# A change to a kernel

A Trainium2 kernel in raw Bass. Each change is traced through the code before it is run; then its result is given, and at the end why.

## The inputs

The reference program's inputs, by name, type and shape:

~~~text
x: float32 [32, 128, 256]
ctx_1024: float32 [32, 128, 256]
mask_BxS2_ik0: int32 [32, 128]
g_xattn: float32 [2]
g_ffn: float32 [2]
L0_xattn_W_Q: float32 [256, 256]
L0_xattn_b_Q: float32 [256]
L0_xattn_W_K: float32 [256, 256]
L0_xattn_b_K: float32 [256]
L0_xattn_W_V: float32 [256, 256]
L0_xattn_b_V: float32 [256]
L0_xattn_W_O: float32 [256, 256]
L0_xattn_b_O: float32 [256]
L0_ffn_router_w: float32 [256, 8]
L0_ffn_router_b: float32 [8]
L0_ffn_W1: float32 [8, 256, 1024]
L0_ffn_b1: float32 [8, 1024]
L0_ffn_W2: float32 [8, 1024, 256]
L0_ffn_b2: float32 [8, 256]
L1_xattn_Wq: float32 [256, 256]
L1_xattn_Wk: float32 [256, 256]
L1_xattn_Wv: float32 [256, 256]
L1_ffn_router_w: float32 [8, 256]
L1_ffn_w_gate: float32 [8, 512, 256]
L1_ffn_w_up: float32 [8, 512, 256]
L1_ffn_w_down: float32 [8, 256, 512]
~~~

## The kernel

This version passes the check below. Parts that the changes do not touch are left out, as marked.

~~~python
from contextlib import ExitStack
import numpy as np
import concourse.bass as bass
from concourse import mybir
F32 = mybir.dt.float32
F32R = mybir.dt.float32r
I32 = mybir.dt.int32
U32 = mybir.dt.uint32
ACT = mybir.ActivationFunctionType
ALU = mybir.AluOpType
AX = mybir.AxisListType
B, S, D, NH, DK = 32, 128, 256, 16, 16
T = B * S
E = 8
F0, F1 = 1024, 512
G = 4
NG = B // G
TS = 256
REG = T + TS
NT = (2 * T - E) // TS + E
ROW = D + 2
W0N = 2 * F0 + 8 * D + 8
W1N = 2 * 2 * F1 + 4 * D
EPS = 1e-5
JIT = 0.02
MAGIC = 0x5F3759DF
NEG_L, NEG_R = 320000.0, 3125.0
NPB, NPT = 3, 3
SHIFT = ((0, 0, 0, 0), (0, 0, 0, 0))
C_ID, C_UT, C_ONE, C_CAUS = 0, 128, 256, 384
C_IOTA = 512
C_REG = C_IOTA + 32
C_LT = C_REG + 32
C_TILE = C_LT + 64
C_TOK = C_TILE + NT - E
C_PAD = C_TOK + 2 * B
NC_ = C_PAD + ROW
def constants():
# ... lines 39 to 44 left out
    c[:, C_IOTA:C_IOTA + 32] = np.tile(np.arange(E), G)
    c[:, C_REG:C_REG + 32] = np.tile(np.arange(E) * REG, G)
# ... lines 47 to 55 left out
    def __init__(self, sem=None, val=None):
        self.sem, self.val, self.used = sem, val, False
class Queue:
    def __init__(self, sem):
        self.sem, self.ops = sem, []
    def __call__(self, fn, *waits):
        tok = Tok(self.sem)
        self.add(fn, waits, tok)
        return tok
    def dma(self, fn, done, *waits):
        tok = done.next()
        self.add(fn, waits, tok)
        return tok
    def add(self, fn, waits, tok):
        flat = []
        for w in waits:
            flat += [x for x in w if x is not None] if isinstance(w, (list, tuple)) else ([] if w is None else [w])
        for w in flat:
            w.used = True
        self.ops.append((fn, flat, tok))
    def number(self):
        n = 0
        for _, _, tok in self.ops:
            if tok.sem is self.sem and tok.used:
                n += 1
                tok.val = n
# ... lines 82 to 98 left out
    def __init__(self, sem):
        self.sem, self.n = sem, 0
    def next(self):
        self.n += 16
        return Tok(self.sem, self.n)
class Ring:
    def __init__(self, bufs):
        self.bufs, self.last, self.i = bufs, [[] for _ in bufs], -1
    def take(self):
        self.i = (self.i + 1) % len(self.bufs)
        was = self.last[self.i]
        self.last[self.i] = []
        return self.bufs[self.i], was, self.last[self.i]
def program(nc, A):
    ctx = ExitStack()
    with ctx:
        def sb(name, shape, dt=F32):
            return ctx.enter_context(nc.sbuf_tensor(name, shape, dt))
        def sem(name):
            return ctx.enter_context(nc.semaphore(name))
        def done(name):
            return Done(sem(name))
        xs_d = nc.dram_tensor("xs_scr", (E * REG, ROW), F32, kind="Internal").ap()
        ys_d = nc.dram_tensor("ys_scr", (2 * T, D), F32, kind="Internal").ap()
        xs1_d = nc.dram_tensor("xs1_scr", (E * REG, ROW), F32, kind="Internal").ap()
        ys1_d = nc.dram_tensor("ys1_scr", (2 * T, D), F32, kind="Internal").ap()
        cst = sb("cst", [128, NC_])
        X = sb("X", [128, B, D])
        KXR = sb("KXR", [128, 2 * 4096], F32R)
        PTR = sb("PTR", [128, 4096], F32R)
        VA = sb("VA", [128, 3, 2, NH, 17])
        WR = sb("WR", [128, 4, 2, 2, D], F32R)
        QR = sb("QR", [128, 2, 2, 2, 512], F32R)
# ... lines 132 to 134 left out
        XR = sb("XR", [128, 2, G, ROW])
        OT = sb("OT", [128, 2, 2, 2, 128], F32R)
        U4 = sb("U4", [128, 4 * ROW + 4 * D])
        MK = sb("MK", [128, 2, G, 128], F32R)
        IR = sb("IR", [128, 128], F32R)
# ... lines 140 to 153 left out
        LG = sb("LG", [128, G, E])
# ... lines 155 to 157 left out
        MM = sb("MM", [128, 2, G, E])
        SEL = sb("SEL", [128, G, E])
        rt = sb("rt", [128, 8, G, E])
        PX = sb("PX", [128, G, E])
        PM = sb("PM", [128, 2, G, E])
        PF = sb("PF", [128, 2, G])
        PI = sb("PI", [128, 2, 2, G], I32)
        GA = sb("GA", [128, 2, 2, B])
        CR = sb("CR", [128, B + 1, E])
# ... lines 167 to 173 left out
        KX = KXR[:, :].rearrange("p (r z m h k) -> p r z m h k", r=2, z=2, m=2, h=8)
        KXF = KXR[:, :].bitcast(F32).rearrange("p (r n) -> p r n", r=2)
        XS = QR[:, 0, :, 0, :]
        WH = KXR[:, 0:4096]
        WL = KXR[:, 4096:8192]
        HH = PTR[:, 0:2048].rearrange("p (f n) -> p f n", f=8)
        HL = PTR[:, 2048:4096].rearrange("p (f n) -> p f n", f=8)
        XT = PTR[:, 0:2048].rearrange("p (z t n) -> p z t n", z=2, t=2)
        CT = PTR[:, 2048:4096].rearrange("p (z t n) -> p z t n", z=2, t=2)
        b2s = XR[:, :, :, :].rearrange("p k g d -> p (k g d)")[:, 3 * 2 * D:4 * 2 * D].rearrange("p (r d) -> p r d", r=2)
        WS = XR[:, :, :, :].rearrange("p k g d -> p (k g d)")[:, 0:4 * 2 * D].rearrange("p (w t n) -> p w t n", w=4, t=2)
        KT = U1[:, 0:4096].bitcast(F32R).rearrange("p (r b z m k) -> p r b z m k", r=2, b=G, z=2, m=2)
        LT = U2[:, 0:1024].rearrange("p (t n) -> p t n", t=2)
        XN = U2[:, 1024:2048].rearrange("p (g d) -> p g d", g=G)
        XR2 = U2[:, 2040:4104].rearrange("p (k g d) -> p k g d", k=2, g=G)
        CX = U2[:, 2048:4096].rearrange("p (r t n) -> p r t n", r=2, t=2)
        PB = U3[:, 0:NPB * 512].rearrange("p (r h k) -> p r h k", r=NPB, h=4)
        PT = U3[:, NPB * 512:(NPB + NPT) * 512].rearrange("p (r h k) -> p r h k", r=NPT, h=4)
        MI = U3[:, 3072:3584].bitcast(I32).rearrange("p (g k) -> p g k", g=G)
        MF = U3[:, 3584:4096].rearrange("p (g k) -> p g k", g=G)
        HB = U3[:, 0:4096].rearrange("p (r f n) -> p r f n", r=2, f=8)
        YF = [u[:, i * 2048:(i + 1) * 2048].rearrange("p (k g d) -> p k g d", k=2, g=G) for u in (U1, U2, U3) for i in range(2)]
        YL = U4[:, 0:8 * D].rearrange("p (r k d) -> p r k d", r=4, k=2)
        ON = U4[:, 4 * D:6 * D].rearrange("p (r d) -> p r d", r=2)
        xt = U4[:, 0:4 * ROW].rearrange("p (r a d) -> p r a d", r=2, a=2)
        yo = U4[:, 4 * ROW:4 * ROW + 4 * D].rearrange("p (r a d) -> p r a d", r=2, a=2)
        PS = [ctx.enter_context(nc.psum_tensor(f"ps{i}", [128, 512], F32)) for i in range(8)]
# ... lines 201 to 220 left out
        def load(dst, src, d=d_w):
            tw.append(sp.dma(lambda e: e.dma_start(dst, src), d))
        xin = A["x"].rearrange("b s d -> s b d")
        t_x = {}
        def load_x(g):
            t_x[g] = sp.dma(lambda e: e.dma_start(X[:, g * G:(g + 1) * G, :], xin[:, g * G:(g + 1) * G, :]), d_x)
# ... lines 227 to 245 left out
        def mm(out, lhsT, rhs, first, last):
            return lambda e: e.matmul(out, lhsT, rhs, start=first, stop=last)
        def halves(dst_h, dst_l, src, waits, waits_dst):
            th_ = act(lambda e: e.activation(dst_h, src, ACT.Copy), waits, waits_dst)
            return low(dst_h, dst_l, src, th_)
        def low(dst_h, dst_l, src, t_high, q=dve):
            return q(lambda e: e.tensor_tensor(dst_l, src, dst_h.bitcast(F32), ALU.subtract), t_high)
        def product(o, left, right, first, last, *waits):
            (wh, wl), (xh, xl) = left, right
            pe(mm(o, wh, xh, first, False), *waits)
            pe(mm(o, wh, xl, False, False))
            return pe(mm(o, wl, xh, False, last))
        last = {}
        def users(key):
            return last.setdefault(key, [])
        def fresh(key):
            was = last.get(key, [])
            last[key] = []
            return was
        def rsqrt_start(r, js, t_stats):
            v = rs[:, r, 0, js]
            t0 = dve(lambda e: e.tensor_scalar(v, mv[:, r, js, 1], EPS, None, ALU.add), t_stats, fresh(("rs", r, js.start)))
            t1 = dve(lambda e: e.tensor_scalar(rsi[:, r, 0, js], v.bitcast(I32), 1, None, ALU.arith_shift_right), t0)
            return dve(lambda e: e.tensor_scalar(rsi[:, r, 1, js], rsi[:, r, 0, js], -1.0, float(MAGIC), ALU.mult, ALU.add), t1)
        def rsqrt_steps(r, js, tc, n, q):
            v, y, a, b = (rs[:, r, i, js] for i in range(4))
            for k in n:
                cur = y if k else rsi[:, r, 1, js].bitcast(F32)
                ta = q(lambda e, c=cur: e.tensor_tensor(a, c, c, ALU.mult), tc)
                tb = q(lambda e: e.tensor_tensor(b, a, v, ALU.mult), ta)
                tb = q(lambda e: e.tensor_scalar(b, b, -0.5, 1.5, ALU.mult, ALU.add), tb)
                tc = q(lambda e, c=cur: e.tensor_tensor(y, c, b, ALU.mult), tb)
            return tc
        def attention_phase(L, t_ysc, also):
# ... lines 280 to 293 left out
            def out_bias():
                if L == 1:
                    return
                bank, was, now = misc.take()
                tb = dve(lambda e: e.tensor_copy(ON[:, 0].rearrange("p (t n) -> p t n", t=2), bqk[:, 2, :, None].to_broadcast([128, 2, 128])), t_load)
                for t in range(2):
                    tp = pe(mm(bank[:, 0:D], ON[:, 0, t * 128:(t + 1) * 128], WS[:, 3, t], t == 0, t == 1), tb, was, t_load)
                users("xr").append(tp)
                users(("on", 0)).append(tp)
                t1 = dve(lambda e: e.tensor_tensor(bo[:, :], bo[:, :], bank[:, 0:D], ALU.add), tp)
                now.append(t1)
                t_bo.append(dve(lambda e: e.tensor_scalar(bo[:, :], bo[:, :], th[:, 0:1], None, ALU.mult), t1, t_th))
            put_off = []
            def load_y(b):
                r = b % 2
                stage[("yl", b)] = sp.dma(lambda e: e.dma_start(
                    YL[:, r], ys_d.rearrange("(k b p) d -> p b k d", k=2, p=128)[:, b]), d_yl[r],
                    t_ysc, fresh(("yl", r)))
            def add_y(b):
                r = b % 2
                t1 = (pool if b >= G else dve)(lambda e: e.tensor_tensor(YL[:, r, 0], YL[:, r, 0], YL[:, r, 1], ALU.add), stage[("yl", b)])
                t2 = dve(lambda e: e.tensor_tensor(X[:, b], X[:, b], YL[:, r, 0], ALU.add), t1)
                users(("yl", r)).append(t2)
                t_xup[("in", b)] = t2
            def load_ctx(g):
                r = g % 2
                stage[("ctx", g)] = sp.dma(lambda e: e.dma_start(
                    CX[:, r], A["ctx_t"].rearrange("(t p) n -> p t n", p=128)[:, :, g * 512:(g + 1) * 512]), d_ctx[r], fresh(("cx", r)))
                if L == 1:
                    stage[("mi", g)] = sp.dma(lambda e: e.dma_start(
                        MI[:, :, :], A["mask_BxS2_ik0"][g * G:(g + 1) * G, :].rearrange("b s -> (b s)").partition_broadcast(128)
                        .rearrange("p (b s) -> p b s", b=G)), d_mi, fresh("mi"))
            def stats1(b):
                g, j = b // G, b % G
                t1 = dve(lambda e: e.bn_stats(st6[:, 0, j], X[:, b]), t_x[g] if L == 0 else t_xup[("in", b)], fresh(("st", 0, j)))
                stage[("st1", b)] = dve(lambda e: e.bn_aggr(mv[:, 0, j], st6[:, 0, j]), t1, fresh(("mv", 0, j)))
            def scale1(g):
                stage[("rs1", g)] = rsqrt_start(0, slice(0, G), [stage[("st1", g * G + j)] for j in range(G)])
            def steps1(g, n):
                stage[("rs1", g)] = rsqrt_steps(0, slice(0, G), stage[("rs1", g)], n, pool if g else dve)
            def norm1(g):
                tl_ = []
                wx = fresh("xn")
                for j in range(G):
                    b = g * G + j
                    tl_.append(dve(lambda e, b=b, j=j: e.tensor_scalar(XN[:, j], X[:, b], mv[:, 0, j, 0:1], rs[:, 0, 1, j:j + 1], ALU.subtract, ALU.mult),
                                   stage[("rs1", g)], wx))
                    users(("mv", 0, j)).append(tl_[-1])
                users(("rs", 0, 0)).extend(tl_)
                t_ln1[g] = tl_
            def mask(g):
                if L == 0:
                    return
                r = g % 2
                ta = pool(lambda e: e.tensor_scalar(MF, MI, -NEG_R, NEG_R, ALU.mult, ALU.add), stage[("mi", g)], fresh("mf"))
                users("mi").append(ta)
                ca = cst[:, None, C_CAUS:C_CAUS + 128].to_broadcast([128, G, 128])
                stage[("mk", g)] = dve(lambda e: e.tensor_tensor(MK[:, r], MF, ca, ALU.add), ta, fresh(("mk", r)))
                users("mf").append(stage[("mk", g)])
            def transposed(src, t, waits_src):
                bank, was, now = misc.take()
                for j in range(G):
                    tp = pe(lambda e, j=j: e.transpose(bank[:, j * 128:(j + 1) * 128], src[:, j, t * 128:(t + 1) * 128], ident),
                            waits_src, was, t_load)
                return bank, tp, now
            def prep_t(g, t):
                bank, tp, now = transposed(XN[:, :, :], t, t_ln1[g])
                ta = act(lambda e: e.activation(XT[:, 0, t], bank[:, :], ACT.Copy), tp, fresh("xt"))
                users("xn").append(tp)
                def rest():
                    tl_ = low(XT[:, 0, t], XT[:, 1, t], bank[:, :], ta)
                    now.append(tl_)
                    stage.setdefault(("xt", g), []).append(tl_)
                put_off.append(rest)
            def prep_ct(g):
                r = g % 2
                ta = act(lambda e: e.activation(CT[:, 0], CX[:, r], ACT.Copy), stage[("ctx", g)], fresh("ct"))
                stage[("ct", g)] = low(CT[:, 0], CT[:, 1], CX[:, r], ta, pool if g else dve)
                users(("cx", r)).append(stage[("ct", g)])
            def proj(dh, dl, w, src, m, t_src, waits_dst, bias, into):
# ... lines 374 to 383 left out
                def rest():
                    if L == 0:
                        tl_ = dve(lambda e: e.scalar_tensor_tensor(dl, o, bias[:, m:m + 1], dh.bitcast(F32), ALU.add, ALU.subtract), ta)
                    else:
                        tl_ = low(dh, dl, o, ta)
                    now.append(tl_)
                    into.append(tl_)
                put_off.append(rest)
                return tp
            def prep_q(g, m):
                q = [QR[:, g % 2, z, m].rearrange("p (b k) -> p b k", b=G) for z in range(2)]
                tp = proj(*q, 0, XT, m, stage[("xt", g)], fresh(("qt", g % 2)), bqk[:, 0, :], t_q.setdefault(g, []))
                users("xt").append(tp)
            def prep_k(g, m):
                r = g % 2
                tp = proj(KT[:, r, :, 0, m], KT[:, r, :, 1, m], 1, CT, m, stage[("ct", g)], fresh(("kt", r)), bqk[:, 1, :],
                          stage.setdefault(("kt", g), []))
                users("ct").append(tp)
            def spread_k(b):
                g, j = b // G, b % G
                r, v = g % 2, b % 2
                w = fresh(("kx", v))
                for h in range(8):
                    hs = slice(16 * h, 16 * h + 16)
                    tk = sp.dma(lambda e, h=h, hs=hs: e.dma_start(
                        KX[hs, v, :, :, h, :].rearrange("p z m k -> p (z m) k").bitcast(F32),
                        KT[hs, r, j].rearrange("p z m k -> p (z m) k").bitcast(F32)),
                        d_k[v], stage[("kt", g)], w, t_kz)
                users(("kt", r)).append(tk)
                t_k[b] = tk
            def prep_v(g, h):
                v = (2 * g + h) % 3
                bank, was, now = misc.take()
# ... lines 417 to 426 left out
            def where(i):
                b = i // 4
                return b, b // G, b % G, (i // 2) % 2, i % 2
# ... lines 430 to 444 left out
            def maxima(i):
                bank, ts, now = t_s[i]
                r = i % 4
                t_m[i] = dve(lambda e: e.tensor_reduce(mx[:, r], bank[:, :].rearrange("p (h k) -> p h k", h=4), AX.X, ALU.min),
                             ts, fresh(("mx", r)))
            def shift(i):
                if not SHIFT[L][i % 4]:
                    return
                r, pb = i % 4, i % NPB
                bank, ts, now = t_s[i]
                t_m[i] = dve(lambda e: e.tensor_tensor(PB[:, pb], bank[:, :].rearrange("p (h k) -> p h k", h=4),
                                                       mx[:, r, :, None].to_broadcast([128, 4, 128]), ALU.subtract), t_m[i], fresh(("pb", pb)))
                now.append(t_m[i])
                users(("mx", r)).append(t_m[i])
            def probs(i):
                r, pb = i % 4, i % NPB
                bank, ts, now = t_s[i]
                if SHIFT[L][i % 4]:
                    t_p[i] = act(lambda e: e.activation(PB[:, pb], PB[:, pb], ACT.Exp, scale=-1.0), t_m[i])
                    return
                wp = fresh(("pb", pb))
                for h in range(4):
                    t_p[i] = act(lambda e, h=h: e.activation(PB[:, pb, h], bank[:, h * 128:(h + 1) * 128], ACT.Exp,
                                                             bias=mx[:, r, h:h + 1], scale=-1.0), t_m[i], wp)
                now.append(t_p[i])
                users(("mx", r)).append(t_p[i])
            def turn(i):
                pb = i % NPB
                bank, was, now = pt_ring.take()
                for h in range(4):
                    tp = pe(lambda e, h=h: e.transpose(bank[:, h * 128:(h + 1) * 128], PB[:, pb, h], ident), was, t_p[i])
                users(("pb", pb)).append(tp)
                t_pt[i] = (bank, tp, now)
            def turned(i):
                pr = i % NPT
                bank, tp, now = t_pt[i]
                t_pt[i] = act(lambda e: e.activation(PT[:, pr].rearrange("p h k -> p (h k)"), bank[:, :], ACT.Copy), tp, fresh(("pt", pr)))
                now.append(t_pt[i])
# ... lines 483 to 516 left out
                bank, was, now = misc.take()
                for t in range(2):
                    tp = pe(lambda e, t=t: e.transpose(bank[:, t * 128:(t + 1) * 128], ON[:, r, t * 128:(t + 1) * 128], ident),
                            was, stage[("on", b)])
                users(("on", r)).append(tp)
                oh, ol = (OT[:, r, z].rearrange("p t n -> p (t n)") for z in range(2))
                ta = act(lambda e: e.activation(oh, bank[:, 0:256], ACT.Copy), tp, fresh(("ot", r)))
                def rest():
                    stage[("ot", b)] = low(oh, ol, bank[:, 0:256], ta)
                    now.append(stage[("ot", b)])
                put_off.append(rest)
            def out_proj(b):
                if L == 1:
                    return
                r = b % 2
                bank, was, now = misc.take()
                for t in range(2):
                    tp = product(bank[:, 0:256], (OT[:, r, 0, t, :], OT[:, r, 1, t, :]), (WR[:, 3, 0, t], WR[:, 3, 1, t]),
                                 t == 0, t == 1, was, stage[("ot", b)], t_ws[3])
                users(("ot", r)).append(tp)
                def rest():
                    t_xup[b] = dve(lambda e: e.scalar_tensor_tensor(X[:, b], bank[:, 0:256], gate_x, X[:, b], ALU.mult, ALU.add), tp, stage[("xb", b)])
                    now.append(t_xup[b])
                put_off.append(rest)
            def stats2(b):
                j = b % G
                t1 = dve(lambda e: e.bn_stats(st6[:, 1, j], X[:, b]), t_xup[b], fresh(("st", 1, j)))
                stage[("st2", b)] = dve(lambda e: e.bn_aggr(mv[:, 1, j], st6[:, 1, j]), t1, fresh(("mv", 1, j)))
            def xr_(g):
                return (XR, "xr") if g < NG - 1 else (XR2, "xr2")
            def of(g, js):
                n = js.stop - js.start
                return slice(g * G + js.start, g * G + js.stop), n, (g, js.start)
            def scale2(g, js):
                bs, n, k = of(g, js)
                stage[("rs2", k)] = rsqrt_start(1, js, [stage[("st2", b)] for b in range(bs.start, bs.stop)])
            def steps2(g, js, n):
                k = of(g, js)[2]
                stage[("rs2", k)] = rsqrt_steps(1, js, stage[("rs2", k)], n, dve if g == NG - 1 else pool)
            def norm2(g, js):
                bs, n, k = of(g, js)
                tl_ = []
                wx = fresh(xr_(g)[1]) if js.start == 0 else []
                for j in range(js.start, js.stop):
                    tl_.append(dve(lambda e, j=j: e.tensor_scalar(
                        xr_(g)[0][:, 0, j, 0:D], X[:, g * G + j], mv[:, 1, j, 0:1], rs[:, 1, 1, j:j + 1], ALU.subtract, ALU.mult),
                        stage[("rs2", k)], wx))
                    users(("mv", 1, j)).append(tl_[-1])
                    users(("rs", 1, js.start)).append(tl_[-1])
                stage[("xr", k)] = tl_
                stage[("wx", k)] = wx
            def copy2(g, js):
                bs, n, k = of(g, js)
                tl_, wx = stage[("xr", k)], stage[("wx", k)]
                more = [act(lambda e: e.activation(xr_(g)[0][:, 1, js, 0:D], xr_(g)[0][:, 0, js, 0:D], ACT.Copy), tl_[-1], wx)]
                for z in range(2):
                    tok = cst[:, C_TOK + z * B + bs.start:C_TOK + z * B + bs.stop]
                    more.append(pool(lambda e, z=z, tok=tok: e.tensor_scalar(xr_(g)[0][:, z, js, D:D + 1].rearrange("p g o -> p (g o)"),
                                                                             tok, 1.0, None, ALU.mult), wx, t_load))
                stage[("xr1", k)] = tl_ + more
            def logits(g, js, t):
                k = of(g, js)[2]
                bank, was, now = misc.take()
                cs = slice(js.start * 128, js.stop * 128)
                for j in range(js.start, js.stop):
                    tp = pe(lambda e, j=j: e.transpose(bank[:, j * 128:(j + 1) * 128], xr_(g)[0][:, 0, j, t * 128:(t + 1) * 128], ident),
                            stage[("xr", k)], was, t_load)
                ta = act(lambda e: e.activation(LT[:, t, cs], bank[:, cs], ACT.Copy), tp, fresh("lt") if js.start == 0 else None)
                now.append(ta)
                users(xr_(g)[1]).append(tp)
                stage.setdefault(("xt2", k), []).append(ta)
            def logits2(g, js):
                bs, n, k = of(g, js)
                bank, was, now = misc.take()
                for j in range(js.start, js.stop):
                    for t in range(2):
                        tp = pe(mm(bank[:, j * E:(j + 1) * E], LT[:, t, j * 128:(j + 1) * 128], rw[:, L, t, :], t == 0, t == 1),
                                was, stage[("xt2", k)], t_load)
                users("lt").append(tp)
                lb = bank[:, js.start * E:js.stop * E].rearrange("p (g e) -> p g e", g=n)
                def rest():
                    w = fresh("lg") if js.start == 0 else None
                    if L == 0:
                        t = dve(lambda e: e.tensor_tensor(LG[:, js], lb, rb[:, None, :].to_broadcast([128, n, E]), ALU.add), tp, w, t_load)
                    else:
                        t = dve(lambda e: e.tensor_copy(LG[:, js], lb), tp, w)
                    now.append(t)
                    stage[("lg", k)] = t
                put_off.append(rest)
            def route(g, js):
                bs, n, k = of(g, js)
                t = stage[("lg", k)]
                first_ = js.start == 0
                tm = [dve(lambda e, j=j: e.max(m8[:, j], LG[:, j]), t) for j in range(js.start, js.stop)]
                ti = [dve(lambda e, j=j: e.max_index(i8[:, j], m8[:, j], LG[:, j]), tm[j - js.start]) for j in range(js.start, js.stop)]
                tf = dve(lambda e: e.tensor_copy(i8f[:, :, js].rearrange("p k g -> p g k"), i8[:, js, 0:2]), ti)
                io = cst[:, C_IOTA:C_IOTA + n * E].rearrange("p (g e) -> p g e", g=n)
                tk = [dve(lambda e, z=z: e.tensor_tensor(MM[:, z, js], io, i8f[:, z, js, None].to_broadcast([128, n, E]), ALU.is_equal),
                          tf, fresh(("mm", z)) if first_ else None) for z in range(2)]
                stage[("sel", k)] = dve(lambda e: e.tensor_tensor(SEL[:, js], MM[:, 0, js], MM[:, 1, js], ALU.add), tk, fresh("sel") if first_ else None)
                stage[("top", k)] = tm, tk
                users("lg").extend(ti)
            def gates(g, js):
                bs, n, key = of(g, js)
                t = stage[("lg", key)]
                tm, tk = stage[("top", key)]
                v1, v2 = m8[:, js, 0], m8[:, js, 1]
                w = fresh("rt") if js.start == 0 else None
                if L == 0:
                    a = rt[:, 0, js, 0]
                    t1 = dve(lambda e: e.tensor_tensor(a, v2, v1, ALU.subtract), tm, w)
                    stage[("gt", key)] = act(lambda e: e.activation(rt[:, 1, js, 0], a, ACT.Exp), t1)
                    return
                tneg = dve(lambda e: e.tensor_scalar(rt[:, 0, js], LG[:, js], -1.0, None, ALU.mult), t, w)
                tabs = dve(lambda e: e.tensor_tensor(rt[:, 0, js], LG[:, js], rt[:, 0, js], ALU.max), tneg)
                te = []
                for k in range(2):
                    vb = m8[:, js, k:k + 1].to_broadcast([128, n, E])
                    a, f, x_ = rt[:, 1 + 3 * k, js], rt[:, 2 + 3 * k, js], rt[:, 3 + 3 * k, js]
                    ta = dve(lambda e, a=a, vb=vb: e.tensor_tensor(a, LG[:, js], vb, ALU.subtract), tm, tabs)
                    tf1 = dve(lambda e, f=f, vb=vb: e.tensor_tensor(f, rt[:, 0, js], vb, ALU.max), tabs, tm)
                    tf2 = dve(lambda e, f=f: e.tensor_scalar(f, f, -JIT, None, ALU.mult), tf1)
                    tf3 = dve(lambda e, f=f, a=a: e.tensor_tensor(f, a, f, ALU.is_ge), tf2, ta)
                    ta2 = dve(lambda e, a=a: e.tensor_scalar(a, a, 0.0, None, ALU.min), tf3)
                    te.append(act(lambda e, a=a, x_=x_: e.activation(x_, a, ACT.Exp), ta2))
                    if k == 1:
                        tq = dve(lambda e, f=f: e.scalar_tensor_tensor(f, MM[:, 0, js], 0.0, f, ALU.is_equal, ALU.mult), tf3, tk)
                    users("lg").append(ta)
                stage[("gt", key)] = te, tq
            def gates2(g, js):
                gs, n, key = of(g, js)
                if L == 0:
                    t3 = dve(lambda e: e.tensor_scalar(rt[:, 2, js, 0], rt[:, 1, js, 0], 1.0, None, ALU.add), stage[("gt", key)])
                    t4 = dve(lambda e: e.reciprocal(GA[:, 0, 0, gs], rt[:, 2, js, 0]), t3)
                    t5 = dve(lambda e: e.tensor_tensor(GA[:, 0, 1, gs], GA[:, 0, 0, gs], rt[:, 1, js, 0], ALU.mult), t4)
                    users("rt").append(t5)
                    stage[("ga", key)] = [t4, t5]
                    return
                te, tq = stage[("gt", key)]
                for k in range(2):
                    f, x_ = rt[:, 2 + 3 * k, js], rt[:, 3 + 3 * k, js]
                    tg_ = dve(lambda e, f=f, x_=x_: e.tensor_tensor(x_, x_, f, ALU.mult), te[k], tq)
                    ts_ = dve(lambda e, x_=x_, k=k: e.tensor_reduce(rt[:, 7, js, k], x_, AX.X, ALU.add), tg_)
                    tr = dve(lambda e, k=k: e.reciprocal(GA[:, 1, k, gs], rt[:, 7, js, k]), ts_)
                    users("rt").append(tr)
                    stage.setdefault(("ga", key), []).append(tr)
            def rows2(g, js):
                gs, n, key = of(g, js)
                for k in range(2):
                    stage[("xr1", key)].append(dve(lambda e, k=k: e.tensor_scalar(
                        xr_(g)[0][:, k, js, D + 1:D + 2].rearrange("p g o -> p (g o)"), GA[:, L, k, gs], th[:, 2 + L:3 + L], None, ALU.mult),
                        stage[("ga", key)], stage[("wx", key)], t_th))
            def rank(g, js):
                bs, n, k = of(g, js)
                bank, was, now = misc.take()
                sv = SEL[:, js].rearrange("p g e -> p (g e)")
                pe(mm(bank[:, 0:n * E], cst[:, C_UT:C_UT + 128], sv, True, True), was, stage[("sel", k)])
                tp = pe(mm(bank[:, 32:32 + n * E], cst[:, C_ONE:C_ONE + 128], sv, True, True))
                users("sel").append(tp)
                stage[("rk", k)] = bank, now, tp
            def rank2(g, js):
                bs, n, k = of(g, js)
                bank, now, tp = stage[("rk", k)]
                tc = t_cr[-1]
                for j in range(n):
                    b = bs.start + j
                    tc = dve(lambda e, b=b, j=j: e.tensor_tensor(CR[:, b + 1], CR[:, b], bank[:, 32 + j * E:32 + (j + 1) * E], ALU.add), tp, tc)
                t_cr.append(tc)
                t1 = dve(lambda e: e.tensor_tensor(PX[:, js], bank[:, 0:n * E].rearrange("p (g e) -> p g e", g=n), CR[:, bs], ALU.add), tc)
                now.append(t1)
                t2 = dve(lambda e: e.tensor_tensor(PX[:, js], PX[:, js], cst[:, C_REG:C_REG + n * E].rearrange("p (g e) -> p g e", g=n), ALU.add), t1)
                t3 = [dve(lambda e, z=z: e.tensor_tensor(PM[:, z, js], MM[:, z, js], PX[:, js], ALU.mult), t2) for z in range(2)]
                users(("mm", 0)).append(t3[0])
                users(("mm", 1)).append(t3[1])
                t4 = dve(lambda e: e.tensor_reduce(PF[:, :, js], PM[:, :, js, :], AX.X, ALU.add), t3)
                r = g % 2
                stage[("pi", k)] = dve(lambda e: e.tensor_copy(PI[:, r, :, js], PF[:, :, js]), t4, fresh(("pi", r)) if js.start == 0 else None)
            def scatter(g, js, z, j):
                r, k = g % 2, of(g, js)[2]
                ts = pool.dma(lambda e: e.indirect_dma_start(
                    xsd, bass.IndirectOffsetOnAxis(ap=PI[:, r, z, j:j + 1], axis=0), xr_(g)[0][:, z, j, :], None),
                    d_sc[r], stage[("pi", k)], stage[("xr1", k)])
                if z == 1 and j == js.stop - 1:
                    users(xr_(g)[1]).append(ts)
                    users(("pi", r)).append(ts)
                    t_scat.append(ts)
            def free_xr2():
                users("xr2").extend(fresh(("cx", 0)) + fresh(("cx", 1)) + fresh("xn"))
            t_cr = [dve(lambda e: e.memset(CR[:, 0], 0.0))]
            NU = 4 * B
            work = {}
            def at(step, fn, *a, early=False):
                work.setdefault((step, early), []).append((fn, a))
            for g in range(NG):
                s0 = 16 * (g - 1)
                at(s0 - 4, load_ctx, g)
                if L == 0 and g:
                    at(s0 - 8, load_x, g)
                at(s0 - 2, prep_ct, g)
                at(s0 + 0, prep_k, g, 0)
                at(s0 + 2, prep_k, g, 1)
                for j in range(G):
                    b = g * G + j
                    at(4 * b - 8, spread_k, b)
                    if L == 1:
                        at(s0 - 5 + j, load_y, b)
                        at(s0 - 3 + j, add_y, b)
                    at(s0 - 2 + j, stats1, b)
                at(s0 + 2, scale1, g)
                at(s0 + 2, steps1, g, (0, 1))
                at(s0 + 3, steps1, g, (2,))
                at(s0 + 5, norm1, g)
                at(s0 + 5, mask, g)
                at(s0 + 6, prep_t, g, 0)
                at(s0 + 6, prep_t, g, 1)
                at(s0 + 8, prep_q, g, 0)
                at(s0 + 10, prep_q, g, 1)
                at(s0 + 12, prep_v, g, 0)
                at(s0 + 14, prep_v, g, 1)
                for j in range(G):
                    b = g * G + j
                    at(4 * b + 6, normal, b, early=True)
                    at(4 * b + 7, turn_o, b)
                    at(4 * b + 9, out_proj, b)
                    at(4 * b + 11, stats2, b)
                parts = [slice(0, G)] if g < NG - 1 else [slice(0, G - 1), slice(G - 1, G)]
                for js in parts:
                    e0 = 16 * g + 4 * js.stop + 8
                    e1, d = (e0 + 8, (2, 4, 5)) if g < NG - 2 else (e0 + 6, (1, 2, 3))
                    at(e0, scale2, g, js)
                    at(e0, steps2, g, js, (0, 1))
                    at(e0 + 1, steps2, g, js, (2,))
                    at(e0 + 3, norm2, g, js)
                    at(e0 + 4, copy2, g, js)
                    at(e0 + 4, logits, g, js, 0)
                    at(e0 + 5, logits, g, js, 1)
                    at(e1, logits2, g, js)
                    at(e1 + d[0], route, g, js)
                    at(e1 + d[0], gates, g, js)
                    at(e1 + d[1], rank, g, js)
                    at(e1 + d[1], gates2, g, js)
                    at(e1 + d[2], rows2, g, js)
                    at(e1 + d[2], rank2, g, js)
                    for n, (z, j) in enumerate([(z, j) for z in range(2) for j in range(js.start, js.stop)]):
                        at(e1 + d[2] + n // 2, scatter, g, js, z, j)
            at(16 * (NG - 1), free_xr2)
            at(1, out_bias)
            for step, fn in also:
                at(step, fn)
            first, end = min(k[0] for k in work), max(k[0] for k in work)
            def on(fn, i):
                if 0 <= i < NU:
                    fn(i)
            for s in range(first, end + 2):
                for fn, a in work.get((s, True), []):
                    fn(*a)
                todo, put_off[:] = put_off[:], []
                for fn in todo:
                    fn()
                on(maxima, s + 3)
                on(shift, s + 2)
                on(probs, s + 2)
                on(turn, s)
                on(turned, s)
                on(scores, s + 4)
                for fn, a in work.get((s, False), []):
                    fn(*a)
                on(weighted, s - 2)
            return t_scat[-2:], t_cr[-1], [t_xup[b] for b in range(B)]
        def pad_rows(L, t_cr):
            xsd = (xs_d, xs1_d)[L]
            t17 = dve(lambda e: e.tensor_tensor(tl[:, 3], CR[:, B], cst[:, C_REG:C_REG + E], ALU.add), t_cr)
            t18 = dve(lambda e: e.tensor_copy(pdi[:, :], tl[:, 3]), t17)
            pad = cst[:, C_PAD:C_PAD + ROW]
            def pads(x, q):
                def put(e):
                    v = e.value_load(pdi[0:1, x:x + 1], min_val=0, max_val=E * REG - TS)
                    return e.dma_start(xsd[bass.ds(v, TS), :].rearrange("(a p) d -> p a d", a=2),
                                       pad[:, None, :].to_broadcast([128, 2, ROW]))
                return q.dma(put, d_pad[x], t18, t_load)
            return pads
        def tile_list(t_cr):
            n = CR[:, B]
            t1 = dve(lambda e: e.tensor_scalar(tli[:, 0], n, float(TS - 1), None, ALU.add), t_cr)
            t2 = dve(lambda e: e.tensor_scalar(tli[:, 1], tli[:, 0], 8, None, ALU.arith_shift_right), t1)
            t3 = dve(lambda e: e.tensor_scalar(tl[:, 0], tli[:, 1], -1.0, 0.0, ALU.add, ALU.max), t2)
            lt = cst[:, C_LT:C_LT + 64].rearrange("p (a b) -> p a b", a=E)
            t4 = dve(lambda e: e.tensor_tensor(tlm[:, :, :], tl[:, 0:1, :].to_broadcast([128, E, E]), lt, ALU.mult), t3)
            t5 = dve(lambda e: e.tensor_reduce(tl[:, 1], tlm[:, :, :], AX.X, ALU.add), t4)
            t6 = dve(lambda e: e.tensor_scalar(tl[:, 2], tl[:, 1], -1.0, None, ALU.add), t5)
            ti = cst[:, C_TILE:C_TILE + NT - E]
            t7 = dve(lambda e: e.tensor_scalar(tv[:, 0], ti, tl[:, 2, E - 1:E], None, ALU.min), t6)
            t8 = dve(lambda e: e.tensor_tensor(tge[:, :, :], tv[:, 0, :, None].to_broadcast([128, NT - E, E]),
                                               tl[:, 1:2, :].to_broadcast([128, NT - E, E]), ALU.is_ge), t7)
            t9 = dve(lambda e: e.tensor_reduce(tv[:, 1], tge[:, :, :], AX.X, ALU.add), t8)
            t10 = dve(lambda e: e.tensor_tensor(tge[:, :, :], tge[:, :, :], tl[:, 0:1, :].to_broadcast([128, NT - E, E]), ALU.mult), t9)
            t11 = dve(lambda e: e.tensor_reduce(tv[:, 2], tge[:, :, :], AX.X, ALU.add), t10)
            t12 = dve(lambda e: e.tensor_tensor(tv[:, 3], tv[:, 0], tv[:, 2], ALU.subtract), t11)
            t13 = dve(lambda e: e.tensor_scalar(tv[:, 2], tv[:, 1], float(REG), float(TS), ALU.mult, ALU.add), t12)
            t14 = dve(lambda e: e.scalar_tensor_tensor(tv[:, 3], tv[:, 3], float(TS), tv[:, 2], ALU.mult, ALU.add), t13)
            t15 = dve(lambda e: e.tensor_copy(tvi[:, 0], tv[:, 1]), t14)
            t16 = dve(lambda e: e.tensor_copy(tvi[:, 1], tv[:, 3]), t15)
            return t16
        def moe_phase(L):
            xsd, ysd = (xs_d, xs1_d)[L], (ys_d, ys1_d)[L]
            WB = [U1, U2]
            WN = (W0N, W1N)[L]
            wsrc = A[("wpack0", "wpack1")[L]]
            NF = (8, 4)[L]
            O2 = (2 * F0, 4 * F1)[L]
            h_ring = Ring([PS[0], PS[1], PS[2], PS[3]])
            x_ring = Ring([PS[6], PS[7]])
            t_wt, t_xl, t_xT, t_b2, t_xi = {}, {}, {}, {}, {}
            t_ys = []
            t_up, t_dn = {}, {}
            up = (0, 1)
            NQ, FW = O2 // (F0, F1)[L], (F0, F1)[L] // 2
            dn = [(x, x + NF * D // 2) for x in (O2, O2 + NF * D // 2)]
            def fetch(i, t_tl, *waits):
                r = i % 2
                def w(e):
                    v = i if i < E else e.value_load(tvi[0:1, 0, i - E:i - E + 1], min_val=0, max_val=E - 1)
                    return e.dma_start(WB[r][:, 0:WN], wsrc[bass.ds(v, 1)].rearrange("e p n -> p (e n)"))
                t_wt[i] = [sp.dma(w, d_fw[r], t_tl if i >= E else None, fresh(("w", r)), *waits)]
            def fetch_x(i, t_tl, *waits):
                r = i % 2
                def xl(e):
                    v = i * REG if i < E else e.value_load(tvi[0:1, 1, i - E:i - E + 1], min_val=0, max_val=E * REG - TS)
                    return e.dma_start(xt[:, r], xsd[bass.ds(v, TS), :].rearrange("(a p) d -> p a d", a=2))
                t_xl[i] = sp.dma(xl, d_fx[r], t_tl if i >= E else None, fresh(("xtile", r)), *waits)
            def fetch_b2(i, t_tl, *waits):
                r = i % 2
                def w2(e):
                    v = i if i < E else e.value_load(tvi[0:1, 0, i - E:i - E + 1], min_val=0, max_val=E - 1)
                    return e.dma_start(b2s[:, r], A["L0_ffn_b2"][bass.ds(v, 1)].rearrange("e n -> (e n)").partition_broadcast(128))
                if L == 0:
                    t_b2[i] = sp.dma(w2, d_b2[r], t_tl if i >= E else None, fresh(("b2", r)), *waits)
            def split(i, part, waits):
                def of(w):
                    if part in up:
                        return w[:, 0:O2].rearrange("p (q f) -> p q f", q=NQ)[:, :, part * FW:(part + 1) * FW]
                    return w[:, part[0]:part[1]]
                src, wh, wl = of(WB[i % 2]), of(WH), of(WL)
                th_ = act(lambda e: e.activation(wh, src, ACT.Copy), t_wt[i], waits)
                q = pool if part in (up[0], dn[1]) else dve
                tl_ = q(lambda e: e.tensor_tensor(wl, src, wh.bitcast(F32), ALU.subtract), th_)
                users(("w", i % 2)).append(tl_)
                return tl_
            def turn_x(i):
                r = i % 2
                bank, was, now = x_ring.take()
                for t in range(2):
                    for a in range(2):
                        tp = pe(lambda e, t=t, a=a: e.transpose(bank[:, t * 256 + a * 128:t * 256 + (a + 1) * 128],
                                                               xt[:, r, a, t * 128:(t + 1) * 128], ident), was, t_xl[i])
                ta = act(lambda e: e.activation(XS[:, 0], bank[:, :], ACT.Copy), tp, fresh("fx"))
                tb = dve(lambda e: e.tensor_tensor(XS[:, 1], bank[:, :], XS[:, 0].bitcast(F32), ALU.subtract), ta)
                now.append(tb)
                t_xT[i] = tb
                ti = dve(lambda e: e.tensor_copy(xi[:, r], xt[:, r, :, D]), t_xl[i], fresh(("xi", r)))
                tg = dve(lambda e: e.tensor_copy(xg[:, r], xt[:, r, :, D + 1]), t_xl[i], fresh(("xg", r)))
                users(("xtile", r)).extend([tp, ti, tg])
                t_xi[i] = [ti, tg]
            def up_parts(i, z, t, f):
                r = i % 2
                c = z * 2 * F1 + t * (F0, F1)[L] + f * 128
                return ((WH[:, c:c + 128], WL[:, c:c + 128]),
                        (XS[:, 0, t * 256:t * 256 + 256], XS[:, 1, t * 256:t * 256 + 256]))
            def hidden(i, half_way):
                r = i % 2
                t_hid[i] = []
                out = []
                wh = fresh(("hb", r))
                if L == 0:
                    b1 = WB[r][:, 2 * F0 + 8 * D:2 * F0 + 8 * D + 8]
                    for f in range(0, NF, 2):
                        bank, was, now = h_ring.take()
                        for ff in (f, f + 1):
                            for t in range(2):
                                tp = product(bank[:, (ff - f) * 256:(ff - f) * 256 + 256], *up_parts(i, 0, t, ff),
                                             t == 0, t == 1, was, t_up[i][ff // (NF // 2)], t_xT[i])
                        for ff in (f, f + 1):
                            ta = act(lambda e, ff=ff, f=f, bank=bank: e.activation(HB[:, r, ff], bank[:, (ff - f) * 256:(ff - f) * 256 + 256],
                                                                                  ACT.Relu, bias=b1[:, ff:ff + 1]), tp, wh, t_wt[i])
                            users(("w", r)).append(ta)
                        now.append(ta)
                        out.append(parts_of_h(r, f, ta))
                        if f % (NF // 2) == NF // 2 - 2:
                            t_hid[i].append(tp)
                            half_way() if f < NF // 2 else None
                else:
                    for f in range(NF):
                        bank, was, now = h_ring.take()
                        for z in range(2):
                            for t in range(2):
                                tp = product(bank[:, z * 256:z * 256 + 256], *up_parts(i, z, t, f), t == 0, t == 1,
                                             was, t_up[i][f // (NF // 2)], t_xT[i])
                        ta = act(lambda e, f=f, bank=bank: e.activation(HB[:, r, f], bank[:, 0:256], ACT.Silu), tp, wh)
                        tb = dve(lambda e, f=f, bank=bank: e.tensor_tensor(HB[:, r, f], HB[:, r, f], bank[:, 256:512], ALU.mult), ta)
                        now.append(tb)
                        if f % 2:
                            out.append(parts_of_h(r, f - 1, tb))
                            t_hid[i].append(tp)
                            half_way() if f < NF // 2 else None
                users("fx").append(tp)
                return out
            t_hid, t_down = {}, {}
            def parts_of_h(r, f, t_h):
                w = t_down.get("last", t_first.get("hh"))
                th_ = dve(lambda e: e.tensor_copy(HH[:, f:f + 2], HB[:, r, f:f + 2]), t_h, w)
                tl_ = dve(lambda e: e.tensor_tensor(HL[:, f:f + 2], HB[:, r, f:f + 2], HH[:, f:f + 2].bitcast(F32), ALU.subtract), th_)
                users(("hb", r)).append(tl_)
                return tl_
            def down(i, t_h):
                r = i % 2
                was = fresh("y")
                t_half = []
                for f in range(NF):
                    for a in range(2):
# ... lines 936 to 962 left out
            def first_weights():
                fetch(0, None, fresh(("kt", 0)), fresh(("kt", 1)))
            def first_split(n):
                if n == 0:
                    t_first["kx"] = fresh(("kx", 0)) + fresh(("kx", 1))
                t_first.setdefault(parts[n][0], []).append(split(0, parts[n][1], t_first["kx"]))
# ... lines 969 to 998 left out
                    def half_way():
                        if i + 1 < NT:
                            t_up[i + 1].append(split(i + 1, 0, t_hid[i][0]))
# ... lines 1002 to 1017 left out
        def everything(*qs):
            out = []
            for q in qs:
                for _, _, tok in reversed(q.ops):
                    if tok.sem is q.sem:
                        out.append(tok)
                        break
            return out
# ... lines 1026 to 1063 left out
        def _(e):
            sp.play(e)
        @block.gpsimd
        def _(e):
            pool.play(e)
        @block.scalar
        def _(e):
            act.play(e)
            e.wait_ge(d_out.sem, d_out.n)
        @block.vector
        def _(e):
            dve.play(e)
        @block.tensor
        def _(e):
            pe.play(e)
def kernel(**inputs):
# ... lines 1080 to 1084 left out
    def rows(w):
        e, k, n = w.shape
        return w.reshape(e, k // 128, 128, n).transpose(0, 2, 1, 3).reshape(e, 128, -1)
    def flip(w):
        return w.transpose(0, 2, 1)
# ... lines 1090 to 1105 left out
    for n, a in data.items():
        a = _np.ascontiguousarray(a)
        arrays[f"in_{n}"] = a
        aps[n] = nc.dram_tensor(f"in_{n}", a.shape, _mybir.dt.from_np(a.dtype), kind="ExternalInput").ap()
    aps["out"] = nc.dram_tensor("out_0", (B, S, D), _mybir.dt.float32, kind="ExternalOutput").ap()
# ... lines 1111 to 1114 left out
~~~

## The check

Each version is built for the chip and then run in the instruction-level simulator with its race detector on. The run must end, and the outputs must be finite and agree with the reference within bounds. A version can fail by a data race, a semaphore race, a deadlock, NaN or inf, wrong values, a read of memory that it has not written, or a refusal by the build. The simulator fills memory that was never written with NaN and refuses most reads of bytes that still belong to an earlier tile.

## Change 1, to the kernel above

~~~diff
--- before.py
+++ after.py
@@ -714,7 +714,7 @@
                     at(s0 - 8, load_x, g)
                 at(s0 - 2, prep_ct, g)
                 at(s0 + 0, prep_k, g, 0)
-                at(s0 + 2, prep_k, g, 1)
+                at(s0 + (2, 1)[L], prep_k, g, 1)
                 for j in range(G):
                     b = g * G + j
                     at(4 * b - 8, spread_k, b)
@@ -729,10 +729,10 @@
                 at(s0 + 5, mask, g)
                 at(s0 + 6, prep_t, g, 0)
                 at(s0 + 6, prep_t, g, 1)
-                at(s0 + 8, prep_q, g, 0)
-                at(s0 + 10, prep_q, g, 1)
-                at(s0 + 12, prep_v, g, 0)
-                at(s0 + 14, prep_v, g, 1)
+                at(s0 + (8, 8)[L], prep_q, g, 0)
+                at(s0 + (10, 10)[L], prep_q, g, 1)
+                at(s0 + (12, 14)[L], prep_v, g, 0)
+                at(s0 + (14, 15)[L], prep_v, g, 1)
                 for j in range(G):
                     b = g * G + j
                     at(4 * b + 6, normal, b, early=True)
~~~

### Trace

1. The diff, hunk by hunk.
   - Hunk 1: `prep_k(g, 1)` moves from step s0+2 to s0+1 when L=1. It touches CT (read), KT, a misc PSUM bank and `put_off`.
   - Hunk 2: `prep_q` keeps s0+8 and s0+10. For L=1, `prep_v(g, 0)` moves from s0+12 to s0+14 and `prep_v(g, 1)` from s0+14 to s0+15. These touch VA slots `(2 * g + h) % 3`, misc banks and the projection source. No shape or space changes. L=0 keeps every step.

2. `prep_k(g,1)` at s0+1. Does it run before its source exists? `prep_ct(g)` is emitted at s0-2, and `stage[("ct", g)]` is set there and waited on. Its `rest` runs at the start of s0+2 and fills `stage[("kt", g)]`. The first `spread_k` of the group is at 4b-8 = 16g-8 = s0+8. Both low parts are listed by then, so this closes.

3. Misc banks. `Ring.take` returns the release list as filled so far, so a bank retaken before its `rest` has run would lose its wait. Every `rest` runs at the start of the next step. Two deferred takes in one step already occur at s0+6 (`prep_t` twice), so the passing code shows at least two banks if its waits are complete. At s0+1 there is one take. At s0+15 there is `prep_v(g,1)` and perhaps `turn_o` (4b+7 = s0+15 for b = 4(g-1)+2). At s0+14 there is one. No more than two deferred takes are seen, so nothing fails here.

4. VA. Is V ready in time? `on(weighted, s - 2)` reaches unit 16g at step 16g+2 = s0+18. `prep_v(g,0)` at s0+14, with any deferral ending at s0+15, precedes that. Half 1 is first needed at unit 16g+8, step s0+26. Slot reuse: load 2g+1 follows load 2g-2 = (g-1, 0), whose last unit 16(g-1)+7 is weighted at s0+9. This closes.

5. CT. It has one copy: `CT = PTR[:, 2048:4096]`, with z and t but no ring dimension. Who overwrites it? `at(s0 - 2, prep_ct, g)`: for group g+1 the step is s0+16-2 = s0+14. Work lists keep insertion order, and group g's entries come before group g+1's.
   - Before: `prep_v(g,1)` at s0+14 was inserted ahead of `prep_ct(g+1)` at the same step, so it was just in time.
   - After: `prep_v(g,0)` sits there, still ahead. `prep_v(g,1)` at s0+15 comes after the overwrite.

6. First trip, L=1, g=0, s0=-16. `prep_v(0,0)` is at -2, then `prep_ct(1)` at -2, then `prep_v(0,1)` at -1. Middle trip, g=3, s0=32: `prep_ct(4)` at 46, `prep_v(3,1)` at 47. Last trip, g=7: no `prep_ct(8)`, so it is clean. Seven of eight groups are affected.

7. Does `prep_v` read CT? Its body is left out. The value projection needs the context as high and low F32R parts. The only such split of the context in the printed lines is CT, while CX is plain F32, so CT is the natural source.

8. Would a wait order the pair? `prep_ct(1)` takes `fresh("ct")` at -2, before `prep_v(0,1)` could register as a user, so the writers do not wait for that read. The reader can wait on `stage[("ct", 0)]`, the old conversion, and nothing printed makes it wait on `stage[("ct", 1)]`. `CT[:, 0]` is written by ScalarE and `CT[:, 1]` by GpSimd (`pool if g else dve`), while TensorE reads. The Trainium skill's architecture overview says that engines run in parallel and synchronize only through semaphores.

9. Could an indirect chain order it? ScalarE tokens reach TensorE through `t_p` and bank releases, which may cover `CT[:, 0]`. For `CT[:, 1]` a Pool increment after the write must reach TensorE. `add_y(5)` at -2 passes Pool to VectorE, but the TensorE waits at -1 printed here come from `t_p` of units whose maxima were emitted earlier. With two or more misc banks and no `turn_o` at -1, the bank taken is not the one that `prep_v(0,0)` just released. No printed edge covers the low half. If a hidden edge did order it, TensorE would read group 1's context for group 0's V, giving wrong values instead.

10. Weighing. The K move, the bank ring and the VA slots hold. The CT lifetime is broken from the first L=1 group. The unordered access to `CT[:, 1]` would be met while the program runs, before any output comparison, so a data race ranks first and wrong values second. The remaining doubt is the unseen body of `prep_v`. The forecast is a failure by data race.

Verdict before the run: it fails with a data race (chance of passing: 5 in 100).

### Result

The version failed with a data race.

~~~text
RaceCondition: Single-core race (core 0)
WRITE(PTR) without proper synchronization with prior op READ(PTR) which is PE instruction #6222, but this WRITE is only synchronized with PE instructions through #6216.
Prior Instruction I-22915 :  PE Matmult out=[dt.float32@ps6_set:[[512, 128], [1, 256]]] in=[dt.float32r@WR_set+2560:[[4096, 128], [1, 256]], dt.float32r@PTR_set+2304:[[4096, 128], [1, 128]]] start_tensor_calc=False stop_tensor_calc=False tile_size=(128, 128) tile_position=(0, 0) 
Current Instruction I-8113 : ACT Activation wait:S[d_ctx1]>=80 out=[dt.float32r@PTR_set+2048:[[4096, 128], [1, 1024]]] in=[dt.float32@U2_set+3072:[[4104, 128], [1, 1024]], 0, 1, 0] func=ActivationFunctionType.Copy  update:S[s_act]++1
~~~

## Trying a fix

Step 5 found this. `d_ctx1>=80` marks the ScalarE write as `prep_ct(1)` of L=1; the read at `PTR_set+2304` is CT's third batch, likely `prep_v(0, 1)`. A repair must emit `prep_ct(g + 1)` after it. Delaying the overwrite keeps every moved step.

~~~diff
--- before.py
+++ after.py
@@ -713,5 +713,5 @@
                 if L == 0 and g:
                     at(s0 - 8, load_x, g)
-                at(s0 - 2, prep_ct, g)
+                at(s0 - (2, 1)[L], prep_ct, g)
                 at(s0 + 0, prep_k, g, 0)
                 at(s0 + (2, 1)[L], prep_k, g, 1)
~~~

For L=1, `prep_ct(g + 1)` now falls at s0+15, where insertion order puts `prep_v(g, 1)` first, so `fresh("ct")` can collect its read. `prep_k(g + 1, 0)` still follows one step later and finds `stage[("ct", g + 1)]` set. No bank or space is added. The risk is the left-out part: how `prep_v` registers its read, and when the expert phase takes over PTR. The original order relied on the same insertion rule, so passing is likely. Chance of passing: 91 in 100.

The patched version passed the check.

The pass confirms that keeping the L=1 `prep_ct(g + 1)` behind `prep_v(g, 1)` closes the race; the patched version was not run on a chip. The patch cures the fault. It gives up one of the two steps between `prep_ct(g)` and `prep_k(g, 0)`, and keeps the change whole. Returning only `prep_v(g, 1)` to s0+14 is another place to mend (not run). The try's "must" is too strong: a second copy of CT, used in turn, could also keep the write off the bytes being read, at the cost of space (not run). That `prep_v` registers its read is a guess at left-out lines.

## Why change 1 failed

The deciding rule comes from `fresh` in the code: a writer waits only for users already registered. Before the change, `prep_v(g,1)` and the next group's `prep_ct` shared step s0+14, and insertion order alone put the reader first. The change emits the L=1 reader one step later, after the writer has collected its waits, so the write does not wait for that read. The Trainium skill says engines synchronize only through semaphores, so a chip could compute V from the wrong context (not run).

The trace in hindsight. The forecast of a data race was right. Steps 5, 6 and 8 decided it.

Step 10 expected the access to `CT[:, 1]` to be met, but the message names the ScalarE write of `CT[:, 0]`. Step 9 had left that high half as possibly covered; it looked for a wait of the read on the write, while the message asks for a wait of the write on the read, which step 8 had found missing.

Step 7 rested on the omitted body of `prep_v`; the message supports it, since a matmul pairs WR+2560, the low part of weight 2, with CT. Steps 3 and 4 relied partly on unseen lines as well. The patched version keeps the K move and both `prep_v` moves, and the check accepts them together.

To carry over. When a consumer of a single-copy buffer moves to a later step, compare its step and its insertion order with the next group's writer. It must register as a user before that writer collects its waits with `fresh`, unless another wait orders the write after the read.
